# A change to a kernel

A Trainium2 kernel in raw Bass. Each change is traced through the code before it is run; then its result is given, and at the end why.

## The inputs

From the reference program:

~~~python
kernel_name = 'mk_macaron_d1_jaxref_r8_6ac093'
~~~

The reference program's inputs, by name, type and shape:

~~~text
L0_attn_x: float32 [1, 2048, 256]
L0_attn_ln1_w: float32 [256]
L0_attn_ln1_b: float32 [256]
L0_attn_ln2_w: float32 [256]
L0_attn_ln2_b: float32 [256]
L0_attn_time_decay: float32 [256]
L0_attn_time_first: float32 [256]
L0_attn_tmk: float32 [256]
L0_attn_tmv: float32 [256]
L0_attn_tmr: float32 [256]
L0_attn_Wk: float32 [256, 256]
L0_attn_Wv: float32 [256, 256]
L0_attn_Wr: float32 [256, 256]
L0_attn_Wo: float32 [256, 256]
L0_attn_cmk: float32 [256]
L0_attn_cmr: float32 [256]
L0_attn_Wck: float32 [1024, 256]
L0_attn_Wcv: float32 [256, 1024]
L0_attn_Wcr: float32 [256, 256]
L0_ffn_lut: float32 [16]
L0_ffn_gate_idx: int32 [688, 256]
L0_ffn_up_idx: int32 [688, 256]
L0_ffn_down_idx: int32 [256, 688]
~~~

## The kernel

This version passes the check below. Parts that the changes do not touch are left out, as marked.

~~~python
from contextlib import ExitStack
import concourse.bass as bass
from concourse import mybir
P = 128
F32 = mybir.dt.float32
F32R = mybir.dt.float32r
I32 = mybir.dt.int32
ALU = mybir.AluOpType
ACT = mybir.ActivationFunctionType
T, C, I, H = 2048, 256, 688, 1024
EPS = 1e-5
NEG_INF = -1e38
CT = 256
NC = T // CT
TT = CT // P
KC = C // P
W = TT * C
IP = 3
# ... lines 19 to 21 left out
KH = H // P
HP = KH // 2
# ... lines 24 to 26 left out
SQUARE = ["Wk", "Wv", "Wr", "Wo", "Wcr"]
LOOP0, LOOP1 = 4, NC
def need(eng, sem, value):
    if isinstance(value, int) and value <= 0:
        return
    eng.wait_ge(sem, value)
def upto(per, index, count):
    if isinstance(count, int) and count <= 0:
        return 0
    return per * (count - 1) + index + 1
def build(nc, x, params, lut, idx_gate, idx_up, idx_down, square, wck, wcv, out):
    with ExitStack() as ctx:
        def sb(name, shape, dt=F32):
            return ctx.enter_context(nc.sbuf_tensor(name, [P, *shape], dt))
        def sem(name):
            return ctx.enter_context(nc.semaphore(name))
        gu = [[ctx.enter_context(nc.psum_tensor(f"gu{i}{j}", [P, 2, CT], F32)) for j in range(2)] for i in range(2)]
        bankA = ctx.enter_context(nc.psum_tensor("bankA", [P, 2, CT], F32))
        bankB = ctx.enter_context(nc.psum_tensor("bankB", [P, 2, CT], F32))
        bankC = ctx.enter_context(nc.psum_tensor("bankC", [P, 2, CT], F32))
        bankT = ctx.enter_context(nc.psum_tensor("bankT", [P, 2, CT], F32))
# ... lines 48 to 53 left out
        ident = sb("ident", [P])
# ... lines 55 to 61 left out
        x_in = sb("x_in", [TT, C])
        z03_tok = sb("z03_tok", [TT, C])
        z12_tok = sb("z12_tok", [TT, C])
        z0 = [sb(f"z0{s}", [KC, CT], F32R) for s in ("_hi", "_lo")]
# ... lines 66 to 68 left out
        x1 = sb("x1", [TT, C])
        EARLY = len(SQUARE) * W + KC * H + KH * C + W
        with nc.sbuf_tensor("early", [P, EARLY], F32) as early:
            pass
        mix = [sb(f"mix{s}", [3, KC, CT], F32R) for s in ("_hi", "_lo")]
        cmix = [sb(f"cmix{s}", [2, KC, CT], F32R) for s in ("_hi", "_lo")]
# ... lines 75 to 94 left out
                v = v.rearrange("p (a b) -> p a b", a=shape[0])
            if len(shape) == 3:
                v = v.rearrange("p (a b c) -> p a b c", a=shape[0], b=shape[1])
            return v
# ... lines 99 to 105 stand in the diff
        xn1 = take(KC, CT + 1)
        xn2 = take(KC, CT + 1)
        dx = take(KC, CT)
        xm = take(2, W)
# ... lines 110 to 114 left out
        n1 = take(KC, CT)
# ... lines 116 to 118 left out
        x2 = take(TT, C)
        x12 = take(TT, C)
        th = take(TT, C)
        x3 = take(TT, C)
# ... lines 123 to 135 stand in the diff
        g_ve, g_pw, g_rs = [[sem(f"g_{n}{k}") for k in range(4)] for n in ("ve", "pw", "rs")]
        g_mr = [sem(f"g_mr{k}") for k in range(4)]
        g_y, g_x12, g_x1k = sem("g_y"), sem("g_x12"), sem("g_x1k")
        a_z = [sem(f"a_z{k}") for k in range(4)]
        a_zh = {k: sem(f"a_zh{k}") for k in (0, 3)}
        v_zl = {k: sem(f"v_zl{k}") for k in (0, 3)}
        p_t = [sem(f"p_t{k}") for k in range(4)]
        p_gu, a_sil, v_h, a_hh, g_hl = ([sem(f"{n}{s}") for s in "AC"] for n in ("p_gu", "a_sil", "v_h", "a_hh", "g_hl"))
        p_dn = [sem(f"p_dn{s}") for s in "AC"]
        v_x1, v_out = sem("v_x1"), sem("v_out")
        a_cy1, a_xn1, v_dx1 = sem("a_cy1"), sem("a_xn1"), sem("v_dx1")
        v_xm, a_xmh, v_xml = sem("v_xm"), sem("a_xmh"), sem("v_xml")
        p_k, p_v, p_r = sem("p_k"), sem("p_v"), sem("p_r")
        v_cyw, v_pp, v_ng, a_er, a_re, a_ex = (sem(n) for n in ("v_cyw", "v_pp", "v_ng", "a_er", "a_re", "a_ex"))
        v_m, v_ab, v_n1, v_n2, g_d1, v_n, g_dn, v_de, v_rc, v_at, v_atl = (
            sem(n) for n in ("v_m", "v_ab", "v_n1", "v_n2", "g_d1", "v_n", "g_dn", "v_de", "v_rc", "v_at", "v_atl"))
        a_ath = sem("a_ath")
        p_wo, v_x2 = sem("p_wo"), sem("v_x2")
        a_cy2, a_xn2, v_dx2 = sem("a_cy2"), sem("a_xn2"), sem("v_dx2")
        v_cm, a_cmh, v_cml = sem("v_cm"), sem("a_cmh"), sem("v_cml")
        p_cr, a_th = sem("p_cr"), sem("a_th")
        p_ck, a_rl, v_h2, a_h2h, g_h2l = (sem(n) for n in ("p_ck", "a_rl", "v_h2", "a_h2h", "g_h2l"))
        p_cv, v_t3, v_x3 = sem("p_cv"), sem("v_t3"), sem("v_x3")
# ... lines 159 to 185 left out
        def wait_slot(eng, slot_of, tile, it, sem_of):
            before = last_user(slot_of, tile, it)
            if before is not None:
                (stage, p), c = before
                need(eng, sem_of[stage], upto(HP if stage == "M" else IP, p, c + 1))
        slices = []
        for p in range(IP):
            c0, c1 = p * 2 * P, min((p + 1) * 2 * P, I)
            for m, wt in enumerate((w_gate, w_up)):
                slices.append((idx_gu[:, m, :, c0:c1], wt[0][:, :, c0:c1], wt[1][:, :, c0:c1], c1 - c0, l_idx[p]))
# ... lines 196 to 207 stand in the diff
        @block.sync
        def _(sp):
            sp.dma_start(lutb[:], lut).then_inc(l_lut, 16)
            def load_x(a):
                need(sp, v_x1, a)
                sp.dma_start(x_in[:], x[bass.ds(a * CT, CT), :].rearrange("(t p) c -> p t c", p=P)).then_inc(s_x, 16)
            for p in range(IP):
                c0, c1 = p * 2 * P, min((p + 1) * 2 * P, I)
                for m, idx in enumerate((idx_gate, idx_up)):
# ... lines 217 to 220 left out
            sp.wait_ge(g_clear, 1)
# ... lines 222 to 242 left out
        def _(pe):
            def product(parts, lo_waits, terms):
                for half in range(2):
                    if half == 1:
                        for s, v in lo_waits:
                            pe.wait_ge(s, v)
                    for n, (o, weight, acts, stationary) in enumerate(terms):
                        for w, x in (((0, 0), (1, 0)) if half == 0 else ((0, 1),)):
                            l, m = (weight[w], acts[x]) if stationary == "weight" else (acts[x], weight[w])
                            first = half == 0 and n == 0 and w == 0 and parts[0]
                            last = half == 1 and n == len(terms) - 1 and parts[1]
                            mm = pe.matmul(o, l, m, start=first, stop=last, skip_group_check=True)
                return mm
# ... lines 256 to 261 left out
            def transposes(k, c, src, free_sem, free_count):
                pe.wait_ge(a_z[k], c + 1)
                need(pe, free_sem, free_count)
# ... lines 265 to 267 left out
                mm.then_inc(p_t[k], 1)
            def time_mix(b, j):
# ... lines 270 to 273 left out
                pe.wait_ge(a_xmh, upto(3, j, b + 1))
                need(pe, free_sem, count)
                product((True, True), [(v_xml, upto(3, j, b + 1))],
                        feat(bank, [w[:, j] for w in w_sq], (0, P), [h[:, j] for h in mix])).then_inc(done, 1)
            def cv(c, free_sem, count):
                pe.wait_ge(free_sem, count)
                for g in range(HP):
                    pe.wait_ge(a_h2h, upto(HP, g, c + 1))
# ... lines 282 to 284 left out
            def gate_up(tile, c, it):
                s, p = "AC".index(tile[0]), tile[1]
                bank, z = gu[BANKS[TILES.index(tile)]], (z0, z3)[s]
                wait_slot(pe, BANKS, tile, it, product_of)
                for m, w in enumerate((w_gate, w_up)):
                    lo_waits = [(v_zl[(0, 3)[s]], c + 1)] if p == 0 and m == 0 else []
                    mm = product((True, True), lo_waits, feat(bank[m], w, (2 * p * P, (2 * p + 1) * P), z))
                mm.then_inc(p_gu[s], 1)
            def down(s, c, bank, pairs):
                for p in pairs:
                    pe.wait_ge(a_hh[s], upto(IP, p, c + 1))
                    mm = product((p == 0, p == IP - 1), [(g_hl[s], upto(IP, p, c + 1))],
                                 tok(bank, w_down, hid, [(k, hid_at("AC"[s], k)) for k in (2 * p, 2 * p + 1)]))
                if pairs[-1] == IP - 1:
                    mm.then_inc(p_dn[s], 1)
# ... lines 300 to 304 left out
            def cr(c):
                pe.wait_ge(a_cmh, upto(2, 0, c + 1))
# ... lines 307 to 310 left out
            def ck(c, g, it):
                if g == 0:
                    pe.wait_ge(a_cmh, upto(2, 1, c + 1))
                if g % 2 == 0:
                    wait_slot(pe, BANKS, ("M", g), it, product_of)
                product((True, True), [(v_cml, upto(2, 1, c + 1))] if g == 0 else [],
                        feat(ck_bank(g), w_ck, (2 * g * P, (2 * g + 1) * P), [h[:, 1] for h in cmix])).then_inc(p_ck, 1)
            def iteration(it, A, B, C_, D):
                a, b, c, d = it, it - 1, it - 2, it - 3
                if D:
                    pe.wait_ge(a_er, c + 1 if C_ else NC)
                    down(1, d, bankC, (0, 1))
                if D:
                    down(1, d, bankC, (2,))
                if B:
# ... lines 326 to 331 stand in the diff
                    transposes(0, a, z03_tok, a_xn1, b + 1)
                if C_:
                    ck(c, 2, it)
# ... lines 335 to 341 stand in the diff
                        pe.wait_ge(a_whi, 2)
                        pe.wait_ge(g_wlo, 2)
                    pe.wait_ge(a_zh[0], a + 1)
                    gate_up(("A", 0), a, it)
# ... lines 346 to 350 left out
                if A:
                    for p in (1, 2):
                        if A and not B:
                            pe.wait_ge(a_whi, 2 * p + 2)
                            pe.wait_ge(g_wlo, 2 * p + 2)
                        gate_up(("A", p), a, it)
                if C_:
                    transposes(3, c, z03_tok, *((v_zl[0], a + 1) if A else (a_xn1, NC) if B else (a_xn2, NC)))
                if A:
# ... lines 360 to 372 stand in the diff
                if C_:
                    gate_up(("C", 1), c, it)
                    gate_up(("C", 2), c, it)
                if B:
                    transposes(2, b, z12_tok, *((v_zl[3], c + 1) if C_ else (v_zl[0], a + 1)))
            pe.wait_ge(g_ident, 2)
            iteration(0, True, False, False, False)
            iteration(1, True, True, False, False)
            iteration(2, True, True, True, False)
            iteration(3, True, True, True, True)
            with pe.Fori(LOOP0, LOOP1) as it:
                iteration(it, True, True, True, True)
            iteration(NC, False, True, True, True)
            iteration(NC + 1, False, False, True, True)
            iteration(NC + 2, False, False, False, True)
        @block.scalar
# ... lines 389 to 399 stand in the diff
                    for j in range(ACT_LEAVES):
# ... lines 401 to 409 stand in the diff
                    split_hi(hi, raw).then_inc(a_raw, 1)
            def normalise(k, c, dst, src, free):
                act.wait_ge(g_rs[k], c + 1)
                for s, v in free:
                    need(act, s, v)
                scale, shift = (rstd[:, k], nbias[:, k]) if k != 1 else (scale2[:, 1], shift2[:, 1])
                for t in range(TT):
                    ins = act.activation(dst[:, t, :], src[:, t, :], ACT.Identity, bias=shift[:, t:t + 1],
                                         scale=scale[:, t:t + 1])
                ins.then_inc(a_z[k], 1)
            def affine(k, c, xn, cy, done, wn, bn, free):
                for s, v in free:
                    need(act, s, v)
                act.copy(xn[:, :, 0:1], xn[:, :, CT:CT + 1]).then_inc(cy, 1)
                act.wait_ge(p_t[k], c + 1)
                act.wait_ge(cy, c + 1)
                for f in range(KC):
                    ins = act.activation(xn[:, f, 1:CT + 1], bankT[:, f, :], ACT.Identity, bias=pcol(bn, f), scale=pcol(wn, f))
                ins.then_inc(done, 1)
            def iteration(it, A, B, C_, D):
                a, b, c, d = it, it - 1, it - 2, it - 3
                if C_:
                    affine(2, c, xn2, a_cy2, a_xn2, "ln2_w", "ln2_b", [(v_cm, upto(2, 1, c))])
                if D:
                    hidden_hi(("C", 2), d, [(p_dn[0], b + 1 if B else NC)])
                if B:
# ... lines 436 to 447 stand in the diff
                    act.activation(th, bankA[:], ACT.Tanh, scale=0.5).then_inc(a_th, 1)
                if C_:
                    relu(c, 0, it)
                if B:
                    mix_hi(mix, b, 0, 3, v_xm, a_xmh, p_k, b)
                free = [(p_dn[0], b + 1 if B else NC), (p_dn[1], d + 1)]
                if C_:
                    relu(c, 1, it)
                    hidden_hi(("M", 0), c, free)
                if A:
# ... lines 458 to 465 stand in the diff
                    relu(c, 2, it)
                    hidden_hi(("M", 1), c, free)
                if B:
                    mix_hi(mix, b, 2, 3, v_xm, a_xmh, p_r, b)
                if C_:
                    relu(c, 3, it)
                    hidden_hi(("M", 2), c, free)
                    hidden_hi(("M", 3), c, free)
                if B:
                    act.activation(warm[:], mhalf[:], ACT.Exp)
                    act.wait_ge(v_ng, b + 1)
                    need(act, g_dn, b)
# ... lines 478 to 486 left out
                    act.activation(ex[:, 2:4], ex[:, 2:4], ACT.Exp, scale=-1.0).then_inc(a_ex, 1)
                    act.wait_ge(p_r, b + 1)
                    need(act, v_de, b)
                    act.activation(flat(er), flat(bankC), ACT.Exp, scale=-1.0).then_inc(a_er, 1)
# ... lines 491 to 504 stand in the diff
                    need(act, p_gu[1], upto(IP, IP - 1, c))
# ... lines 506 to 513 stand in the diff
                    split_hi(att[0][:], n1).then_inc(a_ath, 1)
                if C_:
                    silu(("C", 0), c, it)
                    hidden_hi(("C", 0), c, free)
                    silu(("C", 1), c, it)
                if B:
                    normalise(2, b, z12_tok, x2, [(p_t[1], b + 1)])
                if C_:
                    hidden_hi(("C", 1), c, free)
                    silu(("C", 2), c, it)
            def mix_hi(operand, c, j, per, ready, done, free_sem, count):
                act.wait_ge(ready, upto(per, j, c + 1))
                need(act, free_sem, count)
                split_hi(operand[0][:, j], xm3(j % 2)).then_inc(done, 1)
            def silu(tile, c, it):
                s, i = "AC".index(tile[0]), TILES.index(tile)
                act.wait_ge(p_gu[s], upto(IP, tile[1], c + 1))
                wait_slot(act, SLOTS, tile, it, product_of)
                act.activation(sil[:, SLOTS[i]], flat(gu[BANKS[i]][0]), ACT.Silu).then_inc(a_sil[s], 1)
            def relu(c, g, it):
                act.wait_ge(p_ck, upto(HP, g, c + 1))
                wait_slot(act, SLOTS, ("M", g), it, product_of)
                act.activation(sil[:, SLOTS[TILES.index(("M", g))]], flat(ck_bank(g)), ACT.Relu).then_inc(a_rl, 1)
            def hidden_hi(tile, c, free):
                stage, p = tile
                per, ready, done = {"A": (IP, v_h[0], a_hh[0]), "C": (IP, v_h[1], a_hh[1]), "M": (HP, v_h2, a_h2h)}[stage]
                act.wait_ge(ready, upto(per, p, c + 1))
                for fs, fv in free:
                    need(act, fs, fv)
                whole = hval[:, SLOTS[TILES.index(tile)]].rearrange("p (a b) -> p a b", a=2)
                split_hi(hid[0][:, hid_pair(tile)], whole).then_inc(done, 1)
            def xm3(j):
                return xm[:, j].rearrange("p (a b) -> p a b", a=2)
            act.wait_ge(l_par, 16)
# ... lines 548 to 554 stand in the diff
            iteration(2, True, True, True, False)
            iteration(3, True, True, True, True)
            with act.Fori(LOOP0, LOOP1) as it:
                iteration(it, True, True, True, True)
            iteration(NC, False, True, True, True)
            iteration(NC + 1, False, False, True, True)
            iteration(NC + 2, False, False, False, True)
        @block.vector
        def _(dve):
            def lo(dst, whole, hi):
                return dve.tensor_tensor(dst, whole, hi.bitcast(F32), ALU.subtract)
            def prologue():
                dve.wait_ge(l_lut, 16)
                dve.tensor_tensor(lutd[:], lutb[:, 1:LUT:2], lutb[:, 0:LUT:2], ALU.subtract).then_inc(v_lutd, 1)
                dve.wait_ge(g_ident, 2)
            def constants():
                dve.wait_ge(a_dec, 1)
                dve.tensor_scalar(wdec[:], wdec[:], -1.0, None, ALU.mult).then_inc(v_init, 1)
                dve.wait_ge(v_init, 1)
# ... lines 574 to 590 stand in the diff
                        m = 3 * n + lev
                        need(dve, v_sel, m)
                        dve.tensor_scalar(two(mask, cols), idx, 2 << lev, None, ALU.bitwise_and).then_inc(v_mask, 1)
                        dve.wait_ge(v_mask, m + 1)
                        if lev == 0:
                            dve.wait_ge(a_leaf, n + 1)
                            dve.wait_ge(g_leaf, n + 1)
                        st = 1 << lev
# ... lines 599 to 608 stand in the diff
                dve.memset(xn1[:, :, CT:CT + 1], 0.0)
                dve.memset(xn2[:, :, CT:CT + 1], 0.0)
                dve.memset(state[:, 0, :, CT:CT + 1], NEG_INF)
                dve.memset(state[:, 1:3, :, CT:CT + 1], 0.0).then_inc(v_clear, 1)
                dve.wait_ge(v_clear, 1)
            def stats(k, c, src):
                for t in range(TT):
                    ins = dve.bn_stats(st6[:, k, t, :], src[:, t, :])
                ins.then_inc(v_st[k], 1)
                dve.wait_ge(g_ident, 2)
                dve.wait_ge(v_st[k], c + 1)
                need(dve, g_rs[k], c)
                for t in range(TT):
                    ins = dve.bn_aggr(mv[:, k, t, :], st6[:, k, t, :])
                ins.then_inc(v_mv[k], 1)
            def product(tile, c, it):
                s, i = "AC".index(tile[0]), TILES.index(tile)
                dve.wait_ge(a_sil[s], upto(IP, tile[1], c + 1))
                wait_slot(dve, SLOTS, tile, it, lo_of)
                dve.tensor_tensor(hval[:, SLOTS[i]], sil[:, SLOTS[i]], flat(gu[BANKS[i]][1]), ALU.mult).then_inc(v_h[s], 1)
            def relu_square(c, g, it):
                q = SLOTS[TILES.index(("M", g))]
                dve.wait_ge(a_rl, upto(HP, g, c + 1))
                wait_slot(dve, SLOTS, ("M", g), it, lo_of)
                dve.tensor_tensor(hval[:, q], sil[:, q], flat(ck_bank(g)), ALU.mult).then_inc(v_h2, 1)
# ... lines 634 to 647 left out
            def wkv_scans(b):
# ... lines 649 to 651 left out
                dve.tensor_tensor(kv_m, ex[:, 1], bankB[:], ALU.mult).then_inc(v_m, 1)
# ... lines 653 to 658 left out
            def wkv_new(b):
# ... lines 660 to 662 left out
                dve.tensor_tensor(n2, ex[:, 3], bankB[:], ALU.mult).then_inc(v_n2, 1)
            def wkv_sums(b):
                dve.wait_ge(v_ab, b + 1)
                dve.tensor_tensor(n1, ex[:, 2], state[:, 1, :, 0:CT], ALU.mult).then_inc(v_n1, 1)
                dve.wait_ge(v_n1, b + 1)
                dve.tensor_tensor(n1, n1, n2, ALU.add).then_inc(v_n, 1)
            def wkv_sigmoid(b):
                dve.wait_ge(v_n, b + 1)
                dve.wait_ge(g_dn, b + 1)
                dve.wait_ge(a_er, b + 1)
                dve.scalar_tensor_tensor(n2, er, 1.0, kv_m, ALU.add, ALU.mult).then_inc(v_de, 1)
# ... lines 674 to 676 left out
            def wkv_ratio(b):
                dve.wait_ge(v_rc, KC * (b + 1))
                dve.tensor_tensor(n1, n1, kv_m, ALU.mult).then_inc(v_at, 1)
# ... lines 680 to 686 left out
            def mix_lo(operand, c, j, per, whole, hi, done):
                dve.wait_ge(whole, upto(per, j, c + 1))
                dve.wait_ge(hi, upto(per, j, c + 1))
                lo(operand[1][:, j], xm[:, j % 2].rearrange("p (a b) -> p a b", a=2), operand[0][:, j]).then_inc(done, 1)
# ... lines 691 to 693 left out
            def tmix_whole(b, j):
                if j < 2:
                    free = [(v_cml, upto(2, j, b)), (a_cmh, upto(2, j, b))]
                else:
                    free = [(v_xml, upto(3, 0, b + 1)), (a_xmh, upto(3, 0, b + 1))]
                mix_whole(xn1, j, ("tmk", "tmv", "tmr")[j], free, v_xm)
            def iteration(it, A, B, C_, D):
                a, b, c, d = it, it - 1, it - 2, it - 3
                if D:
                    product(("C", 2), d, it - 1)
                if C_:
                    dve.wait_ge(a_xn2, c + 1)
                    need(dve, v_xm, upto(3, 2, c + 1))
                    dve.tensor_tensor(dx, xn2[:, :, 1:CT + 1], xn2[:, :, 0:CT], ALU.subtract).then_inc(v_dx2, 1)
                    dve.wait_ge(v_dx2, c + 1)
# ... lines 709 to 714 stand in the diff
                if D:
# ... lines 716 to 723 stand in the diff
                    dve.tensor_tensor(dx, xn1[:, :, 1:CT + 1], xn1[:, :, 0:CT], ALU.subtract).then_inc(v_dx1, 1)
                    dve.wait_ge(v_dx1, b + 1)
                    tmix_whole(b, 0)
                if C_:
                    relu_square(c, 0, it)
                if B:
                    tmix_whole(b, 1)
                    mix_lo(mix, b, 0, 3, v_xm, a_xmh, v_xml)
                if C_:
                    relu_square(c, 1, it)
# ... lines 734 to 741 stand in the diff
                if C_:
                    relu_square(c, 2, it)
                if B:
                    mix_lo(mix, b, 2, 3, v_xm, a_xmh, v_xml)
                if C_:
                    relu_square(c, 3, it)
                if B:
# ... lines 749 to 759 stand in the diff
                    dve.wait_ge(v_t3, c + 1)
# ... lines 761 to 778 stand in the diff
                if B:
                    wkv_reciprocal(b, 1)
# ... lines 781 to 795 stand in the diff
                    need(dve, g_x12, c + 1)
# ... lines 797 to 808 stand in the diff
            with dve.Fori(LOOP0, LOOP1) as it:
                iteration(it, True, True, True, True)
            iteration(NC, False, True, True, True)
            iteration(NC + 1, False, False, True, True)
            iteration(NC + 2, False, False, False, True)
        @block.gpsimd
        def _(pool):
            def rsqrt(k, c):
                pool.wait_ge(v_mv[k], c + 1)
                need(pool, a_z[k], c)
                pool.tensor_tensor(veps[:, k], mv[:, k, :, 1], eps[:], ALU.add).then_inc(g_ve[k], 1)
                pool.tensor_tensor(nmean[:, k], mv[:, k, :, 0], minus[:], ALU.mult).then_inc(g_mr[k], 1)
                pool.wait_ge(g_ve[k], c + 1)
                pool.tensor_tensor(rstd[:, k], veps[:, k], mhalf[:], ALU.pow).then_inc(g_pw[k], 1)
                pool.wait_ge(g_pw[k], c + 1)
                pool.wait_ge(g_mr[k], c + 1)
                pool.tensor_tensor(nbias[:, k], nmean[:, k], rstd[:, k], ALU.mult).then_inc(g_rs[k], 1)
            def rsqrt_double(c):
                var, mean = mv[:, 1, :, 1], mv[:, 1, :, 0]
                pool.wait_ge(v_mv[1], c + 1)
                need(pool, a_z[1], c)
                need(pool, g_y, c)
                pool.tensor_tensor(veps2[:, 0], var, eps[:], ALU.add).then_inc(g_ve[1], 1)
                pool.tensor_tensor(nmean[:, 1], mean, minus[:], ALU.mult).then_inc(g_mr[1], 1)
                pool.wait_ge(g_ve[1], 3 * c + 1)
                pool.tensor_tensor(veps2[:, 1], veps2[:, 0], eps[:], ALU.mult).then_inc(g_ve[1], 1)
                pool.wait_ge(g_ve[1], 3 * c + 2)
                pool.tensor_tensor(veps2[:, 1], veps2[:, 1], var, ALU.add).then_inc(g_ve[1], 1)
                pool.wait_ge(g_ve[1], 3 * c + 3)
                pool.tensor_tensor(scale2[:], veps2[:], mhalf[:].unsqueeze(1).to_broadcast([P, 2, TT]), ALU.pow).then_inc(g_pw[1], 1)
                pool.wait_ge(g_pw[1], c + 1)
                pool.wait_ge(g_mr[1], c + 1)
                pool.tensor_tensor(shift2[:], scale2[:], nmean[:, 1:2].to_broadcast([P, 2, TT]), ALU.mult).then_inc(g_rs[1], 1)
            def hidden_lo(tile, c):
                stage, p = tile
                per, ready, done = {"A": (IP, a_hh[0], g_hl[0]), "C": (IP, a_hh[1], g_hl[1]), "M": (HP, a_h2h, g_h2l)}[stage]
                pool.wait_ge(ready, upto(per, p, c + 1))
# ... lines 846 to 857 stand in the diff
                    for j in range(ACT_LEAVES, 8):
# ... lines 859 to 875 stand in the diff
                if C_:
                    pool.wait_ge(v_x2, c + 1)
                    need(pool, v_x3, c)
                    pool.tensor_tensor(x12, x2, x1k, ALU.add).then_inc(g_x12, 1)
                if B:
                    before = c + 1 if isinstance(it, int) else pool.snap(c + 1)
                    pool.wait_ge(g_ident, 2)
                    need(pool, g_x12, before)
                    pool.tensor_scalar(x1k, x1[:], 1.0, 0.0, ALU.mult, ALU.add).then_inc(g_x1k, 1)
                    pool.wait_ge(g_ident, 2)
                    need(pool, v_x2, before)
                    for t in range(TT):
# ... lines 888 to 912 stand in the diff
                    hidden_lo(("C", 1), c)
            idx_last = idx_dn[:, KI - 1, :]
            pool.memset(idx_last, 0).then_inc(g_clear, 1)
# ... lines 916 to 919 left out
            pool.memset(ident[:], 0.0).then_inc(g_ident, 1)
            pool.wait_ge(g_ident, 1)
            pool.affine_select(out=ident[:], in_=ident[:], compare_op=ALU.not_equal, fill=1.0, base=0,
# ... lines 923 to 929 stand in the diff
            iteration(3, True, True, True, True)
            with pool.Fori(LOOP0, LOOP1) as it:
                iteration(it, True, True, True, True)
            iteration(NC, False, True, True, True)
            iteration(NC + 1, False, False, True, True)
            iteration(NC + 2, False, False, False, True)
# ... lines 936 to 963 left out
~~~

## The check

Each version is built for the chip and then run in the instruction-level simulator with its race detector on. The run must end, and the outputs must be finite and agree with the reference within bounds. A version can fail by a data race, a semaphore race, a deadlock, NaN or inf, wrong values, a read of memory that it has not written, or a refusal by the build. The simulator fills memory that was never written with NaN and refuses most reads of bytes that still belong to an earlier tile.

## Change 1, to the kernel above

~~~diff
--- before.py
+++ after.py
@@ -99,7 +99,7 @@
         idx_gu = take(2, KC, I).bitcast(I32)
         idx_dn = take(KI, C).bitcast(I32)
         leaves = [take(8, W), take(8, W)]
-        bit0 = [z12_tok[:].rearrange("p a b -> p (a b)").bitcast(I32), early[:, EARLY - W:EARLY].bitcast(I32)]
+        bit0 = [z12_tok[:].rearrange("p a b -> p (a b)").bitcast(I32), early[:, len(SQUARE) * W:(len(SQUARE) + 1) * W].bitcast(I32)]
         mask = x1[:].rearrange("p a b -> p (a b)").bitcast(I32)
         end = at[0]
         at[0] = 0
@@ -123,13 +123,13 @@
         out_sb = take(TT, C)
         assert at[0] <= end
         raw_sq = [early[:, j * W:(j + 1) * W].rearrange("p (a b) -> p a b", a=KC) for j in range(len(SQUARE))]
-        at_ck, at_cv = len(SQUARE) * W, len(SQUARE) * W + KC * H
+        at_ck, at_cv = (len(SQUARE) + 1) * W, (len(SQUARE) + 1) * W + KC * H
         raw_ck = [early[:, at_ck + k * H:at_ck + (k + 1) * H] for k in range(KC)]
         raw_cv = [early[:, at_cv + k * W:at_cv + (k + 1) * W].rearrange("p (a b) -> p a b", a=2) for k in range(KH // 2)]
         l_par, l_lut, l_dn, l_raw = (sem(f"l_{n}") for n in ("par", "lut", "dn", "raw"))
         l_idx = [sem(f"l_idx{p}") for p in range(IP)]
         s_x, s_out = sem("s_x"), sem("s_out")
-        g_ident, g_clear, g_leaf, g_wlo = (sem(f"g_{n}") for n in ("ident", "clear", "leaf", "wlo"))
+        g_ident, g_clear, g_leaf, g_wlo, g_raw = (sem(f"g_{n}") for n in ("ident", "clear", "leaf", "wlo", "raw"))
         v_init, v_clear, v_lutd, v_bit, v_mask, v_sel, v_raw = (sem(f"v_{n}") for n in ("init", "clear", "lutd", "bit", "mask", "sel", "raw"))
         a_leaf, a_whi, a_dec, a_raw = (sem(f"a_{n}") for n in ("leaf", "whi", "dec", "raw"))
         v_st, v_mv = [[sem(f"v_{n}{k}") for k in range(4)] for n in ("st", "mv")]
@@ -196,12 +196,13 @@
         for p in range(IP):
             slices.append((idx_dn[:, 2 * p:2 * p + 2, :], w_down[0][:, 2 * p:2 * p + 2, :],
                            w_down[1][:, 2 * p:2 * p + 2, :], C, l_dn))
-        NSL, NGU = len(slices), 2 * IP
+        NSL = len(slices)
         ACT_LEAVES = 4
         raws = [(raw_sq[j], w_sq[0][:, j], w_sq[1][:, j]) for j in range(len(SQUARE))]
         raws += [(raw_ck[k], w_ck[0][:, k], w_ck[1][:, k]) for k in range(KC)]
         raws += [(raw_cv[k], w_cv[0][:, 2 * k:2 * k + 2], w_cv[1][:, 2 * k:2 * k + 2]) for k in range(KH // 2)]
-        NRAW = len(raws)
+        NRAW, NSQ = len(raws), len(SQUARE)
+        BETWEEN = {4: 0, 6: 1, 8: 2}
         def two(t, cols):
             return t[:, 0:2 * cols].rearrange("p (k c) -> p k c", k=2)
         block = ctx.enter_context(nc.Block())
@@ -326,6 +327,8 @@
                     transposes(1, b, z12_tok, a_xn2, c + 1)
                 if C_:
                     cr(c)
+                    if C_ and not D:
+                        pe.wait_ge(g_raw, NRAW - NSQ)
                     ck(c, 0, it)
                     ck(c, 1, it)
                 if A:
@@ -335,7 +338,7 @@
                     ck(c, 3, it)
                 if B:
                     if B and not C_:
-                        pe.wait_ge(v_raw, NRAW)
+                        pe.wait_ge(v_raw, NSQ)
                     time_mix(b, 0)
                 if A:
                     if A and not B:
@@ -360,13 +363,16 @@
                     if B:
                         pe.wait_ge(v_n2, b + 1)
                     else:
+                        pe.wait_ge(a_whi, NSL - 1)
+                        pe.wait_ge(g_wlo, NSL - 1)
+                    down(0, a, bankB, (0, 1))
+                if C_:
+                    pe.wait_ge(a_zh[3], c + 1)
+                    gate_up(("C", 0), c, it)
+                if A:
+                    if A and not B:
                         pe.wait_ge(a_whi, NSL)
                         pe.wait_ge(g_wlo, NSL)
-                    down(0, a, bankB, (0, 1))
-                if C_:
-                    pe.wait_ge(a_zh[3], c + 1)
-                    gate_up(("C", 0), c, it)
-                if A:
                     down(0, a, bankB, (2,))
                 if B:
                     att_out(b, *((v_t3, c + 1) if C_ else (v_ng, b + 1)))
@@ -389,11 +395,8 @@
         def _(act):
             def split_hi(dst, src):
                 return act.copy(dst, src)
-            def decode(n0, n1):
-                def hi_of(n):
-                    act.wait_ge(v_sel, 3 * (n + 1))
-                    split_hi(slices[n][1], two(leaves[n % 2][:, 0], slices[n][3])).then_inc(a_whi, 1)
-                for n in range(n0, n1):
+            def decode(between, start):
+                def leaves_of(n):
                     cols = slices[n][3]
                     act.wait_ge(v_bit, n + 1)
                     need(act, g_wlo, n - 1)
@@ -401,9 +404,18 @@
                         ins = act.activation(leaves[n % 2][:, j, 0:2 * cols], bit0[n % 2][:, 0:2 * cols], ACT.Identity,
                                              bias=lutb[:, 2 * j:2 * j + 1], scale=lutd[:, j:j + 1])
                     ins.then_inc(a_leaf, 1)
-                    if n > n0:
-                        hi_of(n - 1)
-                hi_of(n1 - 1)
+                def hi_of(n):
+                    act.wait_ge(v_sel, 3 * (n + 1))
+                    split_hi(slices[n][1], two(leaves[n % 2][:, 0], slices[n][3])).then_inc(a_whi, 1)
+                leaves_of(0)
+                start()
+                leaves_of(1)
+                for n in range(NSL):
+                    hi_of(n)
+                    if n + 2 < NSL:
+                        leaves_of(n + 2)
+                    if n + 1 in BETWEEN:
+                        between(BETWEEN[n + 1])
             def split_raws():
                 act.wait_ge(l_raw, 16 * NRAW)
                 for raw, hi, _ in raws:
@@ -436,12 +448,12 @@
                     normalise(1, b, z12_tok, x1, [(p_t[2], c + 1)])
                 if C_:
                     mix_hi(cmix, c, 0, 2, v_cm, a_cmh, p_cr, c)
+                if C_:
+                    mix_hi(cmix, c, 1, 2, v_cm, a_cmh, p_ck, HP * c)
+                if B:
+                    affine(1, b, xn1, a_cy1, a_xn1, "ln1_w", "ln1_b", [(v_xm, upto(3, 2, b))])
                 if A:
                     normalise(0, a, z03_tok, x_in, [(p_t[3], d + 1)])
-                if B:
-                    affine(1, b, xn1, a_cy1, a_xn1, "ln1_w", "ln1_b", [(v_xm, upto(3, 2, b))])
-                if C_:
-                    mix_hi(cmix, c, 1, 2, v_cm, a_cmh, p_ck, HP * c)
                 if C_:
                     act.wait_ge(p_cr, c + 1)
                     need(act, v_x3, c)
@@ -458,8 +470,6 @@
                     act.wait_ge(p_t[0], a + 1)
                     need(act, p_gu[0], upto(IP, IP - 1, a))
                     split_hi(z0[0][:], bankT[:]).then_inc(a_zh[0], 1)
-                if A and not B:
-                    decode(0, NGU)
                 if B:
                     mix_hi(mix, b, 1, 3, v_xm, a_xmh, p_v, b)
                 if C_:
@@ -491,14 +501,12 @@
                 free = [(p_cv, c + 1)] if C_ else [(p_dn[0], a)]
                 if A:
                     silu(("A", 0), a, it)
+                    silu(("A", 1), a, it)
                     hidden_hi(("A", 0), a, [(p_dn[1], d + 1)])
-                    silu(("A", 1), a, it)
                 if C_:
                     normalise(3, c, z03_tok, x3, [(p_t[0], a + 1) if A else (p_t[3], c)])
                 if A:
                     hidden_hi(("A", 1), a, free)
-                    if A and not B:
-                        decode(NGU, NSL)
                     silu(("A", 2), a, it)
                 if C_:
                     act.wait_ge(p_t[3], c + 1)
@@ -506,8 +514,6 @@
                     split_hi(z3[0][:], bankT[:]).then_inc(a_zh[3], 1)
                 if A:
                     hidden_hi(("A", 2), a, free)
-                    if A and not B:
-                        split_raws()
                 if B:
                     act.wait_ge(v_at, b + 1)
                     need(act, p_wo, b)
@@ -548,7 +554,15 @@
             act.activation(wdec[:], par[:, PARAMS.index("time_decay"), :], ACT.Exp).then_inc(a_dec, 1)
             act.wait_ge(l_lut, 16)
             act.wait_ge(v_lutd, 1)
-            iteration(0, True, False, False, False)
+            def start():
+                normalise(0, 0, z03_tok, x_in, [])
+                act.wait_ge(p_t[0], 1)
+                split_hi(z0[0][:], bankT[:]).then_inc(a_zh[0], 1)
+            def between(p):
+                silu(("A", p), 0, 0)
+                hidden_hi(("A", p), 0, [])
+            decode(between, start)
+            split_raws()
             act.wait_ge(v_clear, 1)
             act.wait_ge(v_init, 3)
             iteration(1, True, True, False, False)
@@ -574,17 +588,18 @@
                 dve.tensor_tensor(upw[:], wdec[:], par[:, PARAMS.index("time_first"), :], ALU.add).then_inc(v_init, 1)
                 dve.wait_ge(v_init, 2)
                 dve.tensor_scalar(nupw[:], upw[:], -1.0, None, ALU.mult).then_inc(v_init, 1)
-            def decode(n0, n1):
+            def decode(between, start):
                 def bit(n):
                     idx, _, _, cols, loaded = slices[n]
                     dve.wait_ge(loaded, 32)
                     need(dve, a_leaf, n - 1)
                     need(dve, g_leaf, n - 1)
                     dve.tensor_scalar(two(bit0[n % 2], cols), idx, 1, None, ALU.bitwise_and).then_inc(v_bit, 1)
-                bit(n0)
-                for n in range(n0, n1):
+                bit(0)
+                start()
+                for n in range(NSL):
                     idx, _, _, cols, _ = slices[n]
-                    if n + 1 < n1:
+                    if n + 1 < NSL:
                         bit(n + 1)
                     tree = leaves[n % 2]
                     for lev in range(3):
@@ -599,10 +614,17 @@
                         dve.copy_predicated(tree[:, 0:8:2 * st, 0:2 * cols],
                                             mask[:, 0:2 * cols].unsqueeze(1).to_broadcast([P, 4 >> lev, 2 * cols]),
                                             tree[:, st:8:2 * st, 0:2 * cols]).then_inc(v_sel, 1)
-            def split_raws():
-                for n, (raw, hi, lo_) in enumerate(raws):
+                    if n + 1 in BETWEEN:
+                        between(BETWEEN[n + 1])
+            def split_squares():
+                for n, (raw, hi, lo_) in enumerate(raws[:NSQ]):
                     dve.wait_ge(a_raw, n + 1)
                     lo(lo_, raw, hi).then_inc(v_raw, 1)
+            def residual(a):
+                dve.wait_ge(p_dn[0], a + 1)
+                need(dve, g_x1k, a)
+                need(dve, a_z[1], a)
+                dve.scalar_tensor_tensor(x1[:], bankB[:], 0.5, x_in[:], ALU.mult, ALU.add).then_inc(v_x1, 1)
             def clear():
                 dve.wait_ge(a_whi, NSL)
                 dve.wait_ge(g_wlo, NSL)
@@ -709,6 +731,7 @@
                     cmix_whole(c, 0)
                     cmix_whole(c, 1)
                     mix_lo(cmix, c, 0, 2, v_cm, a_cmh, v_cml)
+                    mix_lo(cmix, c, 1, 2, v_cm, a_cmh, v_cml)
                 if A:
                     dve.wait_ge(s_x, 16 * (a + 1))
                     stats(0, a, x_in)
@@ -716,8 +739,6 @@
                     dve.wait_ge(p_dn[1], d + 1)
                     need(dve, s_out, 16 * d)
                     dve.scalar_tensor_tensor(out_sb, bankC[:], 0.5, x3, ALU.mult, ALU.add).then_inc(v_out, 1)
-                if C_:
-                    mix_lo(cmix, c, 1, 2, v_cm, a_cmh, v_cml)
                 if B:
                     dve.wait_ge(a_xn1, b + 1)
                     need(dve, v_cm, upto(2, 1, b))
@@ -734,8 +755,6 @@
                 if A:
                     dve.wait_ge(a_zh[0], a + 1)
                     lo(z0[1][:], bankT[:], z0[0][:]).then_inc(v_zl[0], 1)
-                if A and not B:
-                    decode(0, NGU)
                 if B:
                     mix_lo(mix, b, 1, 3, v_xm, a_xmh, v_xml)
                     tmix_whole(b, 2)
@@ -749,11 +768,6 @@
                     wkv_state(b)
                     wkv_scans(b)
                     wkv_new(b)
-                    wkv_sums(b)
-                if A:
-                    product(("A", 0), a, it)
-                if B:
-                    wkv_sigmoid(b)
                 if C_:
                     dve.wait_ge(p_cv, c + 1)
                     dve.scalar_tensor_tensor(th, th, 1.0, bankA[:], ALU.add, ALU.mult).then_inc(v_t3, 1)
@@ -761,18 +775,20 @@
                     dve.wait_ge(g_x12, c + 1)
                     need(dve, v_out, d + 1)
                     dve.scalar_tensor_tensor(x3, th, 0.5, x12, ALU.mult, ALU.add).then_inc(v_x3, 1)
+                if A:
+                    product(("A", 0), a, it)
+                if C_:
                     dve.wait_ge(v_x3, c + 1)
                     stats(3, c, x3)
+                if B:
+                    wkv_sums(b)
+                    wkv_sigmoid(b)
                 if A:
                     product(("A", 1), a, it)
-                if A and not B:
-                    decode(NGU, NSL)
                 if B:
                     wkv_reciprocal(b, 0)
                 if A:
                     product(("A", 2), a, it)
-                if A and not B:
-                    split_raws()
                 if C_:
                     dve.wait_ge(a_zh[3], c + 1)
                     lo(z3[1][:], bankT[:], z3[0][:]).then_inc(v_zl[3], 1)
@@ -781,15 +797,10 @@
                     wkv_ratio(b)
                     dve.wait_ge(a_ath, b + 1)
                     lo(att[1][:], n1, att[0][:]).then_inc(v_atl, 1)
-                if A:
-                    dve.wait_ge(p_dn[0], a + 1)
-                    need(dve, g_x1k, b + 1)
-                    need(dve, a_z[1], b + 1)
-                    dve.scalar_tensor_tensor(x1[:], bankB[:], 0.5, x_in[:], ALU.mult, ALU.add).then_inc(v_x1, 1)
-                    dve.wait_ge(v_x1, a + 1)
-                    stats(1, a, x1)
                 if C_:
                     product(("C", 0), c, it)
+                if A:
+                    residual(a)
                 if B:
                     dve.wait_ge(p_wo, b + 1)
                     dve.wait_ge(g_y, b + 1)
@@ -797,12 +808,24 @@
                     dve.tensor_tensor(x2, bankA[:], y, ALU.add).then_inc(v_x2, 1)
                     dve.wait_ge(v_x2, b + 1)
                     stats(2, b, x2)
+                if A:
+                    dve.wait_ge(v_x1, a + 1)
+                    stats(1, a, x1)
                 if C_:
                     product(("C", 1), c, it)
             prologue()
             constants()
-            iteration(0, True, False, False, False)
+            def start():
+                dve.wait_ge(s_x, 16)
+                stats(0, 0, x_in)
+                dve.wait_ge(a_zh[0], 1)
+                lo(z0[1][:], bankT[:], z0[0][:]).then_inc(v_zl[0], 1)
+            decode(lambda p: product(("A", p), 0, 0), start)
             clear()
+            split_squares()
+            residual(0)
+            dve.wait_ge(v_x1, 1)
+            stats(1, 0, x1)
             iteration(1, True, True, False, False)
             iteration(2, True, True, True, False)
             iteration(3, True, True, True, True)
@@ -846,12 +869,8 @@
                 whole = hval[:, SLOTS[TILES.index(tile)]].rearrange("p (a b) -> p a b", a=2)
                 pool.tensor_tensor(hid[1][:, hid_pair(tile)], whole, hid[0][:, hid_pair(tile)].bitcast(F32),
                                    ALU.subtract).then_inc(done, 1)
-            def decode(n0, n1):
-                def lo_of_slice(n):
-                    _, hi, lo_, cols, _ = slices[n]
-                    pool.wait_ge(a_whi, n + 1)
-                    pool.tensor_tensor(lo_, two(leaves[n % 2][:, 0], cols), hi.bitcast(F32), ALU.subtract).then_inc(g_wlo, 1)
-                for n in range(n0, n1):
+            def decode(between, start):
+                def leaves_of(n):
                     cols = slices[n][3]
                     pool.wait_ge(v_bit, n + 1)
                     need(pool, a_whi, n - 1)
@@ -859,17 +878,27 @@
                         ins = pool.tensor_scalar(leaves[n % 2][:, j, 0:2 * cols], bit0[n % 2][:, 0:2 * cols],
                                                  lutd[:, j:j + 1], lutb[:, 2 * j:2 * j + 1], ALU.mult, ALU.add)
                     ins.then_inc(g_leaf, 1)
-                    if n > n0:
-                        lo_of_slice(n - 1)
-                lo_of_slice(n1 - 1)
+                leaves_of(0)
+                start()
+                leaves_of(1)
+                for n in range(NSL):
+                    _, hi, lo_, cols, _ = slices[n]
+                    pool.wait_ge(a_whi, n + 1)
+                    pool.tensor_tensor(lo_, two(leaves[n % 2][:, 0], cols), hi.bitcast(F32), ALU.subtract).then_inc(g_wlo, 1)
+                    if n + 2 < NSL:
+                        leaves_of(n + 2)
+                    if n + 1 in BETWEEN:
+                        between(BETWEEN[n + 1])
+            def split_rest():
+                for n, (raw, hi, lo_) in enumerate(raws[NSQ:]):
+                    pool.wait_ge(a_raw, NSQ + n + 1)
+                    pool.tensor_tensor(lo_, raw, hi.bitcast(F32), ALU.subtract).then_inc(g_raw, 1)
             def iteration(it, A, B, C_, D):
                 a, b, c, d = it, it - 1, it - 2, it - 3
                 if D:
                     hidden_lo(("C", 2), d)
                 if A:
                     rsqrt(0, a)
-                    if A and not B:
-                        decode(0, NGU)
                 if C_:
                     for g in range(HP):
                         hidden_lo(("M", g), c)
@@ -888,25 +917,24 @@
                         ins = pool.tensor_scalar(y[:, t], x1[:, t], scale2[:, 0, t:t + 1], shift2[:, 0, t:t + 1],
                                                  ALU.mult, ALU.add)
                     ins.then_inc(g_y, 1)
+                    if B and not C_:
+                        split_rest()
                     pool.wait_ge(v_ab, b + 1)
                     pool.wait_ge(a_ex, 2 * b + 2)
                     pool.tensor_tensor(kv_m, ex[:, 2], state[:, 2, :, 0:CT], ALU.mult).then_inc(g_d1, 1)
                     pool.wait_ge(g_d1, b + 1)
                     pool.tensor_tensor(kv_m, kv_m, ex[:, 3], ALU.add).then_inc(g_dn, 1)
+                if C_:
+                    rsqrt(3, c)
                 if A:
                     hidden_lo(("A", 0), a)
-                if C_:
-                    rsqrt(3, c)
-                if A:
                     hidden_lo(("A", 1), a)
-                if A and not B:
-                    decode(NGU, NSL)
                 if A:
                     hidden_lo(("A", 2), a)
+                if B:
+                    rsqrt(2, b)
                 if C_:
                     hidden_lo(("C", 0), c)
-                if B:
-                    rsqrt(2, b)
                 if A:
                     rsqrt_double(a)
                 if C_:
@@ -923,7 +951,8 @@
                                pattern=[[-1, P]], channel_multiplier=1).then_inc(g_ident, 1)
             pool.wait_ge(v_lutd, 1)
             pool.wait_ge(g_ident, 2)
-            iteration(0, True, False, False, False)
+            decode(lambda p: hidden_lo(("A", p), 0), lambda: rsqrt(0, 0))
+            rsqrt_double(0)
             pool.wait_ge(v_clear, 1)
             iteration(1, True, True, False, False)
             iteration(2, True, True, True, False)
~~~

### Trace

**Step 1. Inventory of the diff.**
- `bit0[1]` moves to words 2560..3072 of `early`; `at_ck` and `at_cv` each move up by `W`.
- New semaphore `g_raw`. `NGU` is removed; `NSQ = 5` and `BETWEEN = {4: 0, 6: 1, 8: 2}` are added.
- PE: a wait on `g_raw` before `ck` of iteration 2, `v_raw` wait lowered to `NSQ`, `down` waits split into `NSL - 1` and `NSL`.
- Act: `decode(between, start)` runs over all nine slices, with leaves issued two ahead. Iteration 0 becomes `start`, `between`, `split_raws`; some mixes, `affine` and `silu` move.
- DVE: `decode` takes `start` and `between`, with bits still one ahead. `split_squares` and `residual` are new; wkv, `stats` and `product` calls are reordered.
- Pool: `decode` in the Act style, `split_rest` on `g_raw`, and `rsqrt` and `hidden_lo` reordered.

**Step 2. Does the new layout of `early` fit, and does it stay clear of its readers?** Squares take 5*512 = 2560 words, so bits lie at 2560..3072. `raw_ck` takes 2048 words to 5120 and `raw_cv` 4*512 = 2048 words to 7168. `EARLY` = 2560 + 2048 + 2048 + 512 = 7168, an exact fit. `mix` is 2*1536 = 3072 words and covers squares and bits. `cmix` is 2*1024 words and covers `raw_ck`. What stands over 5120..7168 is in left-out lines and is not guessed at.

**Step 3. Can `mix` or `cmix` be written while the raw data is still read?** `mix` is first written in iteration 1, behind `v_xm`. The DVE issues that after `split_squares`, which waits on `a_raw`, and after `clear`, which waits on `a_whi` and `g_wlo` at `NSL`. `cmix` is first written in iteration 2. In iteration 1 the DVE has waited in `wkv_sigmoid` with `dve.wait_ge(g_dn, b + 1)`, and Pool issues that increment after `split_rest`. Each Q7 core works through its own share in order, and an instruction completes only when all eight have finished, as the Trainium skill states under "GPSIMD Engine Reference". That line closes it.

**Step 4. Do the new weight waits cover their reads?** `time_mix` and `cr` read only square weights, and `v_raw` 5 covers them. `NRAW` = 5 + 2 + 4 = 11, so `g_raw` must reach 6, which `split_rest` supplies once per raw. The `down` of pairs 0 and 1 reads slices 6 and 7, and counts of 8 cover these; pair 2 reads slice 8 and waits for 9. All agree.

**Step 5. Does `start` complete on every engine?** DVE: `bit(0)` sets `v_bit` to 1, then `stats(0, 0, x_in)` raises `v_mv[0]`, then it waits for `a_zh[0]` 1. Pool: `leaves_of(0)` needs `v_bit` 1, then `rsqrt(0, 0)` raises `g_rs[0]`. Act: `leaves_of(0)`, then `normalise` after `g_rs[0]`, then it waits for `p_t[0]`. PE transposes after `a_z[0]`. Act splits and raises `a_zh[0]`; the DVE writes `z0[1]` and raises `v_zl[0]`. No wait here points forward, so all reach their loops.

**Step 6. First trips of the decode loops.**
- DVE n=0: `bit(1)` needs no earlier leaf (`need` with 0 returns), so `v_bit` = 2. The tree waits for `a_leaf` 1 and `g_leaf` 1, and ends with `v_sel` = 3.
- Act issued `leaves_of(1)` on `v_bit` 2. At n=0 `hi_of(0)` waits for `v_sel` 3, then `leaves_of(2)` waits for `v_bit` 3 and `g_wlo` 1.
- DVE n=1: `bit(2)` waits for `a_leaf` and `g_leaf` at 1, giving `v_bit` = 3. Act may go on.
- Leaf buffers: `leaves_of(2)` rewrites `leaves[0]` after Act's own `hi_of(0)` and after `g_wlo` 1. Pool waits for `a_whi` 1 and its own subtraction precedes. The reuse is guarded.

**Step 7. The trip with the first `between`: does the order of bit, leaf and product agree across engines?** DVE calls so far: `bit(0)`, then `bit(n + 1)` at the head of each trip. After trip n=2, `v_bit` = 4. Trip n=3 issues `bit(4)`, giving `v_bit` = 5, runs its three levels to `v_sel` = 12, and then meets

`if n + 1 in BETWEEN: between(BETWEEN[n + 1])`

with n + 1 = 4, that is `product(("A", 0), 0, 0)`. Its first line is `dve.wait_ge(a_sil[s], upto(IP, tile[1], c + 1))`, and `upto(3, 0, 1)` = 1. `bit(5)` stands at the head of trip n=4, behind this wait.

Act in its trip n=3: `hi_of(3)` passes on `v_sel` 12. Next `if n + 2 < NSL: leaves_of(n + 2)` calls `leaves_of(5)`, whose first line is `act.wait_ge(v_bit, n + 1)`, that is `v_bit >= 6`. Only after it comes `between(0)`, with `silu(("A", 0), 0, 0)`, the first instruction to raise `a_sil[0]`.

So the DVE holds at `a_sil[0] >= 1` with `v_bit` at 5, while Act holds at `v_bit >= 6` with `a_sil[0]` at 0.

**Step 8. Can anything else release either side?** The printed increment of `v_bit` is in `bit` alone, once per slice. `a_sil[0]` is raised by `silu` on tiles of stage A, and every such call by Act is in `between` or in later iterations. The two waits are on in-order queues: the Trainium skill's "PSUM" page calls the ScalarE and VectorE queues strict FIFO. Neither can go round its wait. The trees of slices 0 to 3 need `a_leaf` 4 at most, which Act has given with `leaves_of(3)`, so the DVE does arrive at the product.

**Step 9. Pool and PE at that point.** Pool has the same shape: after the subtraction of slice 3 it calls `leaves_of(5)`, which waits for `v_bit` 6 and holds too. PE has slices 0 to 3: `gate_up(("A", 0))` ran on `a_whi` 2, and `a_whi` reaches 4. Tile A1 can be made, but tile A2 needs `a_whi` 6, which never comes. The PE holds as well.

**Step 10. Was this cycle absent before?** The removed `decode(n0, n1)` had no product between slices, and its leaves ran one slice ahead, behind a bit also one ahead. Where `between` is called, Act and Pool run leaves two slices ahead while the DVE's bits are one ahead. In trips without a `between` this only delays Act until the next DVE trip. A `between` at the foot of the DVE trip is what turns the delay into a cycle.

**Step 11. The later reordering, briefly.** `residual(a)` waits for `g_x1k` and `a_z[1]` at `a`, and a = b + 1 keeps the former counts. `stats(1, a, x1)` follows `v_x1`. These are reached only after the decode, so they cannot come first.

**Step 12. Weighing.** The circular wait between DVE and Act at slice 3 is independent of timing: it rests on program order on two queues and on counts 5 against 6. Nothing traced before it races or reads unwritten bytes. The forecast is a hang in the prologue, before any output is written.

Verdict before the run: it deadlocks (chance of passing: 3 in 100).

### Result

The version deadlocked.

~~~text
DeadlockException: Deadlock detected!
simulate(): machine quiescent with 6 timeline(s) still parked — deadlock:
  Core 0: DVE waits for ACT, ACT waits for DVE.
  The program has branches, so an instruction said to be still to come may never run.
  Core 0: DVE is stuck at I-3323 (TensorTensor, kernel.py:650): a_silA (Sem166) is 0 and must be >= 1. ACT I-2477 (Activation, kernel.py:538) would add 1, but comes 6 instructions after I-2471, where ACT is stuck; 14 more instructions would add to it.
  Core 0: ACT is stuck at I-2471 (EventSemaphore, just before kernel.py:404): v_bit (Sem117) is 5 and must be >= 6. DVE I-3327 (TensorScalarPtr, kernel.py:597) would add 1, but comes 2 instructions after I-3323, where DVE is stuck; 3 more instructions would add to it.
  Core 0: SP is stuck at I-76 (DMACopy, kernel.py:214): v_x1 (Sem176) is 0 and must be >= 1. DVE I-3433 (TensorScalarPtr, kernel.py:627) would add 1, but comes 58 instructions after I-3323, where DVE is stuck; 4 more instructions would add to it.
  Core 0: PL is stuck at I-4353 (EventSemaphore, just before kernel.py:878): v_bit (Sem117) is 5 and must be >= 6. DVE I-3327 (TensorScalarPtr, kernel.py:597) would add 1, but comes 2 instructions after I-3323, where DVE is stuck; 3 more instructions would add to it.
  Core 0: PE is stuck at I-181 (EventSemaphore, just before kernel.py:255): a_whi (Sem122) is 4 and must be >= 6. ACT I-2481 (TensorCopy, kernel.py:397) would add 1, but comes 8 instructions after I-2471, where ACT is stuck; 4 more instructions would add to it.
~~~

## Trying a fix

Step 7 found it: DVE I-3323 is the first `between` product, wanting `a_silA` 1; ACT I-2471 and PL I-4353 are the `leaves_of(5)` waits for `v_bit` 6, still 5. The bits must run two ahead, issued before `between`, matching both leaf loops.

~~~diff
--- before.py
+++ after.py
@@ -598,8 +598,7 @@
                 bit(0)
                 start()
+                bit(1)
                 for n in range(NSL):
                     idx, _, _, cols, _ = slices[n]
-                    if n + 1 < NSL:
-                        bit(n + 1)
                     tree = leaves[n % 2]
                     for lev in range(3):
@@ -615,4 +614,6 @@
                                             mask[:, 0:2 * cols].unsqueeze(1).to_broadcast([P, 4 >> lev, 2 * cols]),
                                             tree[:, st:8:2 * st, 0:2 * cols]).then_inc(v_sel, 1)
+                    if n + 2 < NSL:
+                        bit(n + 2)
                     if n + 1 in BETWEEN:
                         between(BETWEEN[n + 1])
~~~

Before the first product, `bit(5)` now raises `v_bit` to 6. It needs both leaf counts at 4, already required by tree 3, so its wait closes no cycle and protects `bit0[1]`. Later trips follow the same arithmetic, ending with `bit(8)` in trip 6. The two bit buffers suffice. The remaining risk is a fault hidden behind the hang, in the reordered iterations or the left-out overlays of `early`. Chance of passing: 77 in 100.

The patched version passed the check.

The patched version passed; it was not run on a chip. The patch cures the fault and gives up neither an overlap nor a part of the change: `bit(n + 2)` needs the leaf counts of n + 1 that `lev == 0` of the same trip already awaited. "The bits must run two ahead" is too strong: by the printed order, ACT and Pool could instead call `leaves_of(n + 2)` after `between`, untested. The run found nothing hidden behind the hang.

## Why change 1 failed

The deciding rule, from the code and the message, is that two waits on in-order queues block for good when every increment that could still satisfy each of them sits behind the other. Before the change no product stood between the slices of one `decode` call. By the same arithmetic the foot call at n + 1 = 6 would also have blocked (7 against 8; not run). A chip would hang too: the Trainium skill's "PSUM" page calls the ScalarE and VectorE queues strict FIFO, and its "Debugging Trainium Hangs" lists unsatisfiable semaphore waits as a cause.

The trace in hindsight. Step 7 decided it, and steps 8 and 9 hold with it: the message confirms the counts 5 against 6 and `a_silA` at 0, the parked Pool, and PE waiting for `a_whi` 6 with 4 reached. Step 10's account of the lookahead, two on ACT and Pool against one on DVE, agrees with the repair, which brings the DVE's bits to two as well. The pass of the patched version closes the doubts raised in steps 2 to 5 and 11 as far as the simulator checks them. Step 2 left the owner of words 5120..7168 open, on left-out lines.

To carry over. When work is interleaved into a software-pipelined loop shared by several in-order engines, compare at the inserted call how far each engine has run ahead: list which increment each queue still holds behind its wait, with the counts of that trip.
